# Leaky ReLU of the second layer's attention scores, rebuilt on the scalar engine inside a hand-timed multi-graph schedule

A Trainium2 kernel in Tile, reviewed for correctness before it was run.

## The reference

~~~python
import numpy as np
import jax
import jax.numpy as jnp
def _softmax(x, axis=-1):
    return jax.nn.softmax(x, axis=axis)
def _gelu(x):
    return jax.nn.gelu(x, approximate=True)
def _silu(x):
    return jax.nn.silu(x)
def _sigmoid(x):
    return jax.nn.sigmoid(x)
def _layernorm(x, axis=-1, eps=1e-5):
    m = jnp.mean(x, axis=axis, keepdims=True)
    v = jnp.var(x, axis=axis, keepdims=True)
    return (x - m) / jnp.sqrt(v + eps)
def _scatter_add(tgt, idx, src, axis=0):
    return tgt.at[idx].add(src)
def _segment_sum(src, seg, n):
    return jax.ops.segment_sum(src, seg, n)
kernel_name = 'mk_adj_seq_d2_adj_256_7a4ec2'
def setup_inputs(seed: int = 0):
    np.random.seed(seed)
    _w = jnp.asarray
    def _rec_inputs():
        import jax
        import jax.numpy as jnp
        _gk = jax.random.key(seed)
        x = -0.0005207 + 1.001 * jax.random.normal(jax.random.fold_in(_gk, 1), (64, 256, 256), jnp.float32)
        _a = jax.random.bernoulli(jax.random.fold_in(_gk, 2), 0.015625, (64, 256, 256))
        _a = jnp.logical_or(_a, jnp.swapaxes(_a, -1, -2))
        _a = jnp.logical_or(_a, jnp.eye(256, dtype=bool))
        adj = _a.astype(jnp.int32)
        return x, adj
    x, adj = _rec_inputs()
    def _L0_gnn_setup():
        import jax, jax.numpy as jnp
        import numpy as np
        B, N, D = (8, 1024, 256)
        H = 8
        DH = D // H
        R = 4
        FF = 1024
        EPS = 1e-05
        def _lin(k, fan_in, shape):
            return jax.random.normal(k, shape, jnp.float32) * (1.0 / np.sqrt(fan_in))
        def _ln(x, g, b):
            m = x.mean(-1, keepdims=True)
            v = ((x - m) ** 2).mean(-1, keepdims=True)
            return (x - m) * jax.lax.rsqrt(v + EPS) * g + b
        key = jax.random.key(seed)
        ks = jax.random.split(key, 16)
        src = jax.random.normal(ks[0], (B, N, D), jnp.float32)
        adj_matrix = jax.random.randint(ks[1], (B, N, N), 0, 5, dtype=jnp.int32)
        Wq = _lin(ks[2], D, (D, D))
        bq = jnp.zeros((D,), jnp.float32)
        Wk = _lin(ks[3], D, (D, D))
        bk = jnp.zeros((D,), jnp.float32)
        Wv = _lin(ks[4], D, (R, D, D))
        bv = jnp.zeros((R, D), jnp.float32)
        Wo = _lin(ks[5], D, (D, D))
        bo = jnp.zeros((D,), jnp.float32)
        W1 = _lin(ks[6], D, (D, FF))
        b1 = jnp.zeros((FF,), jnp.float32)
        W2 = _lin(ks[7], FF, (FF, D))
        b2 = jnp.zeros((D,), jnp.float32)
        g1 = jnp.ones((D,), jnp.float32)
        beta1 = jnp.zeros((D,), jnp.float32)
        g2 = jnp.ones((D,), jnp.float32)
        beta2 = jnp.zeros((D,), jnp.float32)
        return dict(src=src, adj_matrix=adj_matrix, Wq=Wq, bq=bq, Wk=Wk, bk=bk, Wv=Wv, bv=bv, Wo=Wo, bo=bo, W1=W1, b1=b1, W2=W2, b2=b2, g1=g1, beta1=beta1, g2=g2, beta2=beta2)
    _L0_gnn_all = _L0_gnn_setup()
    _L0_gnn_in = {k: v for k, v in _L0_gnn_all.items() if k in ('Wq', 'bq', 'Wk', 'bk', 'Wv', 'bv', 'Wo', 'bo', 'W1', 'b1', 'W2', 'b2', 'g1', 'beta1', 'g2', 'beta2', )}
    del _L0_gnn_all
    def _L1_gnn_setup():
        import jax, jax.numpy as jnp
        import numpy as np
        ALPHA = 0.2
        EPS = 1e-05
        NEG = -9000000000000000.0
        H, DH = (8, 32)
        def _layernorm(x, g, b):
            mu = jnp.mean(x, axis=-1, keepdims=True)
            var = jnp.mean(jnp.square(x - mu), axis=-1, keepdims=True)
            return (x - mu) * jax.lax.rsqrt(var + EPS) * g + b
        key = jax.random.key(seed)
        ks = jax.random.split(key, 6)
        w, n, d = (4, 2048, 256)
        feats = jax.random.normal(ks[0], (w, n, d), dtype=jnp.float32)
        adj = jax.random.randint(ks[1], (w, n, n), 0, 2, dtype=jnp.int32)
        adj = adj.at[:, jnp.arange(n), jnp.arange(n)].set(1)
        s = 0.06
        Wq = jax.random.normal(ks[2], (d, H * DH), dtype=jnp.float32) * s
        Wk = jax.random.normal(ks[3], (d, H * DH), dtype=jnp.float32) * s
        Wv = jax.random.normal(ks[4], (d, H * DH), dtype=jnp.float32) * s
        Wffn = jax.random.normal(ks[5], (H * DH, H * DH + d), dtype=jnp.float32) * 0.05
        g1 = jnp.ones((H * DH,), jnp.float32)
        b1 = jnp.zeros((H * DH,), jnp.float32)
        g2 = jnp.ones((H * DH,), jnp.float32)
        b2 = jnp.zeros((H * DH,), jnp.float32)
        return {'features': feats, 'adj': adj, 'Wq': Wq, 'Wk': Wk, 'Wv': Wv, 'Wffn': Wffn, 'g1': g1, 'b1': b1, 'g2': g2, 'b2': b2}
    _L1_gnn_all = _L1_gnn_setup()
    _L1_gnn_in = {k: v for k, v in _L1_gnn_all.items() if k in ('Wq', 'Wk', 'Wv', 'Wffn', 'g1', 'b1', 'g2', 'b2', )}
    del _L1_gnn_all
    return {
        "x": x,
        "adj": adj,
        "L0_gnn_Wq": _L0_gnn_in["Wq"],
        "L0_gnn_bq": _L0_gnn_in["bq"],
        "L0_gnn_Wk": _L0_gnn_in["Wk"],
        "L0_gnn_bk": _L0_gnn_in["bk"],
        "L0_gnn_Wv": _L0_gnn_in["Wv"],
        "L0_gnn_bv": _L0_gnn_in["bv"],
        "L0_gnn_Wo": _L0_gnn_in["Wo"],
        "L0_gnn_bo": _L0_gnn_in["bo"],
        "L0_gnn_W1": _L0_gnn_in["W1"],
        "L0_gnn_b1": _L0_gnn_in["b1"],
        "L0_gnn_W2": _L0_gnn_in["W2"],
        "L0_gnn_b2": _L0_gnn_in["b2"],
        "L0_gnn_g1": _L0_gnn_in["g1"],
        "L0_gnn_beta1": _L0_gnn_in["beta1"],
        "L0_gnn_g2": _L0_gnn_in["g2"],
        "L0_gnn_beta2": _L0_gnn_in["beta2"],
        "L1_gnn_Wq": _L1_gnn_in["Wq"],
        "L1_gnn_Wk": _L1_gnn_in["Wk"],
        "L1_gnn_Wv": _L1_gnn_in["Wv"],
        "L1_gnn_Wffn": _L1_gnn_in["Wffn"],
        "L1_gnn_g1": _L1_gnn_in["g1"],
        "L1_gnn_b1": _L1_gnn_in["b1"],
        "L1_gnn_g2": _L1_gnn_in["g2"],
        "L1_gnn_b2": _L1_gnn_in["b2"],
    }
def reference(x, adj, L0_gnn_Wq, L0_gnn_bq, L0_gnn_Wk, L0_gnn_bk, L0_gnn_Wv, L0_gnn_bv, L0_gnn_Wo, L0_gnn_bo, L0_gnn_W1, L0_gnn_b1, L0_gnn_W2, L0_gnn_b2, L0_gnn_g1, L0_gnn_beta1, L0_gnn_g2, L0_gnn_beta2, L1_gnn_Wq, L1_gnn_Wk, L1_gnn_Wv, L1_gnn_Wffn, L1_gnn_g1, L1_gnn_b1, L1_gnn_g2, L1_gnn_b2):
    import jax
    import jax.numpy as jnp
    def _L0_gnn_ref(src, adj_matrix, Wq, bq, Wk, bk, Wv, bv, Wo, bo, W1, b1, W2, b2, g1, beta1, g2, beta2):
        import jax, jax.numpy as jnp
        import numpy as np
        B, N, D = (8, 1024, 256)
        H = 8
        DH = D // H
        R = 4
        FF = 1024
        EPS = 1e-05
        def _lin(k, fan_in, shape):
            return jax.random.normal(k, shape, jnp.float32) * (1.0 / np.sqrt(fan_in))
        def _ln(x, g, b):
            m = x.mean(-1, keepdims=True)
            v = ((x - m) ** 2).mean(-1, keepdims=True)
            return (x - m) * jax.lax.rsqrt(v + EPS) * g + b
        Bb, Nn, Dm = src.shape
        h, dh = (H, Dm // H)
        q = (src @ Wq + bq).reshape(Bb, Nn, h, dh).transpose(0, 2, 1, 3)
        k = (src @ Wk + bk).reshape(Bb, Nn, h, dh).transpose(0, 2, 1, 3)
        scores = jnp.einsum('bhid,bhjd->bhij', q, k) / np.sqrt(dh)
        attn = jax.nn.softmax(scores, axis=-1)
        out = jnp.zeros_like(q)
        for r in range(Wv.shape[0]):
            v_r = (src @ Wv[r] + bv[r]).reshape(Bb, Nn, h, dh).transpose(0, 2, 1, 3)
            mask = (adj_matrix == r)[:, None]
            out = out + jnp.einsum('bhij,bhjd->bhid', attn * mask, v_r)
        attn_out = out.transpose(0, 2, 1, 3).reshape(Bb, Nn, Dm) @ Wo + bo
        x = _ln(src + attn_out, g1, beta1)
        ff = jax.nn.gelu(x @ W1 + b1, approximate=False) @ W2 + b2
        return _ln(x + ff, g2, beta2)
    def _L1_gnn_ref(features, adj, Wq, Wk, Wv, Wffn, g1, b1, g2, b2):
        import jax, jax.numpy as jnp
        import numpy as np
        ALPHA = 0.2
        EPS = 1e-05
        NEG = -9000000000000000.0
        H, DH = (8, 32)
        def _layernorm(x, g, b):
            mu = jnp.mean(x, axis=-1, keepdims=True)
            var = jnp.mean(jnp.square(x - mu), axis=-1, keepdims=True)
            return (x - mu) * jax.lax.rsqrt(var + EPS) * g + b
        w, n, d = features.shape
        def heads(x):
            return x.reshape(w, n, H, DH).transpose(0, 2, 1, 3)
        q = heads(features @ Wq)
        k = heads(features @ Wk)
        v = heads(features @ Wv)
        e = jnp.einsum('whqd,whkd->whqk', q, k)
        e = jnp.where(e >= 0, e, ALPHA * e)
        attn = jax.nn.softmax(jnp.where(adj[:, None] > 0, e, NEG), axis=-1)
        h = jnp.einsum('whqk,whkd->whqd', attn, v)
        h = h.transpose(0, 2, 1, 3).reshape(w, n, H * DH)
        out = _layernorm(h, g1, b1)
        out = jnp.concatenate([out, features], axis=-1) @ Wffn.T
        out = _layernorm(out, g2, b2)
        return out + features
    x = _L0_gnn_ref(x, adj, L0_gnn_Wq, L0_gnn_bq, L0_gnn_Wk, L0_gnn_bk, L0_gnn_Wv, L0_gnn_bv, L0_gnn_Wo, L0_gnn_bo, L0_gnn_W1, L0_gnn_b1, L0_gnn_W2, L0_gnn_b2, L0_gnn_g1, L0_gnn_beta1, L0_gnn_g2, L0_gnn_beta2)
    x = _L1_gnn_ref(x, adj, L1_gnn_Wq, L1_gnn_Wk, L1_gnn_Wv, L1_gnn_Wffn, L1_gnn_g1, L1_gnn_b1, L1_gnn_g2, L1_gnn_b2)
    return x
~~~

## The kernel before

This version passed the check below.

Parts that the change does not touch are left out, as marked.

~~~python
import math
from contextlib import ExitStack
import concourse.bass as bass
import concourse.tile as tile
from concourse import mybir
from concourse.masks import make_identity
from concourse._compat import with_exitstack
F32 = mybir.dt.float32
I32 = mybir.dt.int32
AF = mybir.ActivationFunctionType
ALU = mybir.AluOpType
AX = mybir.AxisListType
PSUM = bass.MemoryType.PSUM
EPS = 1e-5
ALPHA = 0.2
NEG = -9000000000000000.0
LOWEST = -3.0e38
LIMIT = 1.0e30
P = 128
D = 256
H, DH = 8, 32
KC = 2
NT = 2
HG = 2
HEAD, TAIL = 2, 3
HPG = 4
SCALE = 1.0 / math.sqrt(DH)
# ... lines 28 to 33 left out
def in_order(programs, starts, period, first, last):
    ops = []
    for g, p in enumerate(programs):
        edge = first[g] if g < len(first) else last[g - len(programs)] if g >= len(programs) - len(last) else None
        at = edge or [starts[o.name] for o in p]
        ops += [(round(g * period + t, 3), o) for t, o in zip(at, p)]
    return [o for _, o in sorted(ops, key=lambda x: x[0])]
TAGS = {
    "xT": ([KC, D], F32, 1),
# ... lines 43 to 75 left out
COLS = (
# ... lines 77 to 79 left out
ROWS = (
# ... lines 81 to 83 left out
PARTS = {"o0": ["o0/0", "o0/1"], "o1": ["o1/0", "o1/1"], "hT": [f"hT/{f}" for f in range(0, 8, 2)]}
STRIPS = ("pk0", "pk1", "pq1", "pwo", "pv1", "pva0",)
PERIOD = 50.00
STARTS = {
# ... lines 88 to 113 left out
FIRST = [
# ... lines 115 to 180 left out
LAST = [
# ... lines 182 to 243 left out
def fast_path(nc, tc, a, out, bad):
    x_d, xT_d, adjT_d = a["x"], a["xT"], a["adjT"]
    B = x_d.shape[0]
    FF = a["L0_gnn_W1"].shape[1]
    FC = FF // P
    with ExitStack() as ctx:
        const = ctx.enter_context(tc.tile_pool(name="const", bufs=1))
        work = ctx.enter_context(tc.tile_pool(name="work", bufs=1))
        ps = ctx.enter_context(tc.tile_pool(name="ps", bufs=1, space=PSUM))
        far = ctx.enter_context(tc.tile_pool(name="far", bufs=1, space=bass.MemoryType.DRAM))
        ctx.enter_context(tc.manual_schedule())
        def weight(name, chunks, n=D):
            return const.tile([P, chunks, n], F32, name=name)
        wq0, wk0, wo = weight("wq0", KC), weight("wk0", KC), weight("wo", KC)
        wv0 = const.tile([P, KC, 2, D], F32, name="wv0")
# ... lines 259 to 261 left out
        cols = const.tile([P, a["cols"].shape[1]], F32, name="cols")
        rows = const.tile([P, len(ROWS) - 2, D], F32, name="rows")
# ... lines 264 to 276 left out
        bf = const.tile([P, D], F32, name="bf")
        HF = FF // 2
        w1t = const.tile([P, 3, HF], F32, name="w1t")
        w2t = const.tile([P, 3, 4, P], F32, name="w2t")
        ones = const.tile([P, P], F32, name="ones")
        nc.vector.memset(ones, 1.0)
        mean_w = const.tile([P, P], F32, name="mean_w")
        nc.vector.memset(mean_w, 1.0 / D)
        neg_half = const.tile([P, NT], F32, name="neg_half")
        nc.vector.memset(neg_half, -0.5)
        eps, zero = const.tile([P, NT], F32, name="eps"), const.tile([P, NT], F32, name="zero")
        nc.vector.memset(eps, EPS)
        nc.vector.memset(zero, 0.0)
        half = const.tile([P, 1], F32, name="half")
        nc.vector.memset(half, -0.5)
        ident = const.tile([P, P], F32, name="ident")
        make_identity(nc, ident)
        FLAGS = 13
        flags = const.tile([P, B, FLAGS], F32, name="flags")
        junk = const.tile([P, NT * D], mybir.dt.bfloat16, name="junk")
# ... lines 297 to 300 left out
        def at_(g, name):
            key = (g, name)
            if key not in tiles:
# ... lines 304 to 307 left out
                tiles[key] = pool.tile(
# ... lines 309 to 312 left out
        def program(g):
# ... lines 314 to 327 left out
            def load(name, ap):
                op("SP", [], [name], lambda: nc.sync.dma_start(out=T(name), in_=ap))
            def strips(dst):
                width = DH if dst in STRIPS else P
# ... lines 332 to 408 left out
            def stats(src, n, part=None, scaled=False):
                part = part or (lambda t: T(src)[:, t, :])
                def emit():
                    for t in range(NT):
# ... lines 413 to 422 left out
                op("DVE", [src], [f"mv{n}:mv", f"st{n}:st"], emit)
                op("POOL", [f"mv{n}"], [f"rs{n}:rs", f"ve{n}:ve", *extra], emit_rs)
            def normalise(src, n, dst):
                def emit():
# ... lines 427 to 440 left out
            def rows_op(dst, src, other, alu, also=()):
                name = dst.partition(":")[0]
                op("POOL", [src, *also], [dst], lambda: nc.gpsimd.tensor_tensor(T(name), T(src), spread(other), alu))
            def score(q, k, hg, n):
                def emit():
                    s, qT, kT = [T(f"s{n}{hg}{pair}") for pair in range(2)], T(q), T(k)
                    for c in range(NT):
                        for j in range(HPG):
# ... lines 449 to 452 left out
                            )
                op("PE", [q, k], [f"s{n}{hg}{pair}:s" for pair in range(2)], emit)
                for t in ("e", "m", "es"):
                    for pair in range(2):
                        tags[f"{t}{n}{hg}{pair}"] = t
            def exps(src, dst, scale, pair, flag):
                def emit():
                    kw = {} if flag is None else dict(accum_out=flags[:, g, flag : flag + 1])
                    nc.scalar.activation(T(dst), T(src), AF.Exp, scale=scale, **kw)
                op("ACT", [src], [dst], emit, flag is not None)
            def without_edges(src, dst, pair):
                op(
                    "DVE", [src, "neg"], [dst],
                    lambda: nc.vector.tensor_tensor(
                        T(dst), T(src), T("neg")[:, None].to_broadcast([P, 2, NT, D]), ALU.add
                    ),
                )
            def weighted(parts, sums, dst):
                def emit():
                    po = T(dst)
                    for n, (v, e) in enumerate(parts):
                        for c in range(NT):
                            for j in range(HPG):
# ... lines 476 to 478 left out
                                )
                    chunks = [lambda j, c=c: T(f"{e}{j // 2}")[:, j % 2, c, :] for c in range(NT)]
                    if sums is not None:
                        chunks = [lambda j: T(f"{sums}{j // 2}")[:, j % 2, :]]
                    for c, es in enumerate(chunks):
                        for j in range(HPG):
# ... lines 485 to 489 left out
            def divide(hg, n):
                po, rd, o = f"po{n}{hg}", f"rd{n}{hg}", f"o{n}"
                op("DVE", [po], [f"{rd}:rd"], lambda: nc.vector.reciprocal(T(rd), T(po)[:, 1, :]))
                op(
                    "DVE", [po, rd], [f"{o}/{hg}"],
                    lambda: nc.vector.tensor_tensor(T(o)[:, hg, :], T(po)[:, 0, :], T(rd), ALU.mult),
                )
                f = 9 + HG * n + hg
                op(
                    "DVE", [po], [],
                    lambda: nc.vector.tensor_reduce(flags[:, g, f : f + 1], T(po)[:, 1, :], AX.X, ALU.min),
                    True,
                )
            def halves_added(eng, e, dst, pair):
                on = nc.vector if eng == "DVE" else nc.gpsimd
                op(
                    eng, [e], [dst],
                    lambda: on.tensor_tensor(T(dst), T(e)[:, :, 0, :], T(e)[:, :, 1, :], ALU.add),
                )
            def copy_act(src, dst):
                name = dst.partition(":")[0]
                op("ACT", [src], [dst], lambda: nc.scalar.copy(T(name), T(src)))
            def combos(src, dst):
                def emit():
# ... lines 514 to 518 left out
                    nc.gpsimd.tensor_tensor(s[:, 3], a12, s[:, 1], ALU.subtract)
                op("POOL", [src], [f"{dst}:S"], emit)
            def products(name, banks, mult, whole, sums, weights, keep, add, q):
                X, Y, W = banks
# ... lines 523 to 525 left out
                def multiply(bank, k, first):
                    op("PE", [*(whole if k in (1, 2, 4) else sums)[k], weights], [bank], lambda: mult(bank_of(bank), k, first))
                multiply(X, 1, True)
                multiply(W, 2, True)
# ... lines 530 to 548 left out
            if g == 0:
# ... lines 550 to 569 left out
                op(
                    "SP", [], ["shifts:z"],
                    lambda: nc.sync.dma_start(
                        out=T("shifts").rearrange("p r d -> p (r d)"),
                        in_=a["rows"][len(ROWS) - 2 :].rearrange("r d -> (r d)").partition_broadcast(P),
# ... lines 575 to 616 left out
                    for c in range(KC):
                        nc.vector.tensor_tensor(wf[:, c, :], wf[:, c, :], T("pmean")[:, 0, :], ALU.subtract)
                op("DVE", ["c_wv01", "c_rows0"], ["c_wv"], emit_difference)
                op("DVE", ["c_rows1", "shifts"], ["c_shifts"], emit_shifts)
                op("DVE", ["c_cols"], ["wide:rd"], emit_wide)
                op("PE", ["wide", "c_wfT"], ["pbf:g"], emit_bf)
                op("DVE", ["pbf"], ["c_scaled"], emit_scaled)
                op("PE", ["c_scaled"], ["pmean:g"], emit_mean)
                op("DVE", ["pmean"], ["c_wf"], emit_centred)
            load("xT", xT_d[g].rearrange("(c p) n -> p c n", p=P))
            load("res", x_d[g].rearrange("(t p) d -> p t d", p=P))
            load("adj", adjT_d[g].rearrange("(t p) n -> p t n", p=P))
            op(
                "POOL", ["adj"], ["neg"],
                lambda: nc.gpsimd.tensor_scalar(T("neg"), T("adj"), -1.0, -NEG, ALU.add, ALU.mult),
            )
            op(
                "ACT", ["adj"], [],
                lambda: nc.scalar.activation(
                    junk, T("adj").rearrange("p t n -> p (t n)"), AF.Square, bias=half,
                    accum_out=flags[:, g, 8:9],
                ),
                True,
            )
            rows_op("res", "res", bo, ALU.add, ["c_rows0"])
            linear_T(wq0, "xT", "pq0", ["c_wq0"])
            with_bias_act("pq0", "q0", bq)
            tags.update(q0="q", k0="k", q1="q", k1="k", v0="v", o0="oT", o1="oT", hT="hT")
            linear_T(wk0, "xT", "pk0", ["c_wk0"])
            with_bias_act("pk0", "k0", bk)
            for t in range(NT):
                def emit_v(t=t):
                    pv, s = T(f"pva{t}"), T("xT")
                    for c in range(KC):
                        for r in strips(f"pva{t}"):
                            nc.tensor.matmul(
                                pv[r].rearrange("p r d -> p (r d)"),
                                lhsT=s[:, c, t * P + r.start : t * P + r.stop],
                                rhs=wv0[:, c].rearrange("p r d -> p (r d)"), start=(c == 0), stop=(c == KC - 1),
                            )
                op("PE", ["xT", "c_wv"], [f"pva{t}:g"], emit_v)
                op(
                    "DVE", [f"pva{t}", "c_wv"], [f"v0/{t}"],
                    lambda t=t: nc.vector.tensor_tensor(
                        T("v0")[:, t].rearrange("p r d -> p (r d)"), T(f"pva{t}").rearrange("p r d -> p (r d)"),
                        bv, ALU.add,
                    ),
                )
            for hg in range(HG):
                score("q0", "k0", hg, 0)
                for pair in range(2):
                    exps(f"s0{hg}{pair}", f"e0{hg}{pair}", SCALE, pair, 2 * hg + pair)
                    without_edges(f"s0{hg}{pair}", f"m0{hg}{pair}", pair)
                    exps(f"m0{hg}{pair}", f"m0{hg}{pair}", SCALE, pair, None)
                    halves_added("POOL", f"e0{hg}{pair}", f"es0{hg}{pair}", pair)
                head = lambda j, hg=hg: slice((hg * HPG + j) * DH, (hg * HPG + j + 1) * DH)
                op(
                    "PE", ["v0/0", "v0/1", *(f"{t}0{hg}{p}" for t in ("e", "m", "es") for p in range(2))], [f"po0{hg}:g"],
                    weighted(
                        [
                            (lambda c, j, head=head: T("v0")[:, c, 0, head(j)], f"e0{hg}"),
                            (lambda c, j, head=head: T("v0")[:, c, 1, head(j)], f"m0{hg}"),
                        ],
                        f"es0{hg}", f"po0{hg}",
                    ),
                )
                divide(hg, 0)
            linear([("o0", c, wo[:, c, :]) for c in range(KC)], "pwo", ["c_wo"])
            add_dve("pwo", "pwo", "res")
            stats("pwo", 0, scaled=True)
            normalise_act("pwo", 0, "y0")
            y0r = turn("y0")
            with_gain(y0r, "y0T:yT", g10c, be10c)
            rows_op("r1:res", "y0", g10, ALU.mult, ["c_rows1"])
            rows_op("r1", "r1", be10, ALU.add, ["c_shifts"])
            combos("y0T", "y0S")
            def mult_h(bank, k, first):
                y, s = T("y0T"), T("y0S")
                mov = operand(k, y[:, 0, :P], y[:, 1, :P], y[:, 1, P:], [s[:, i] for i in range(4)])
                w = {1: w1[:, 0, :HF], 2: w1[:, 1, :HF], 3: w1[:, 1, HF:], 4: w1t[:, 2], 5: w1t[:, 0], 6: w1t[:, 1], 7: w1[:, 0, HF:]}[k]
                out_ = bank.rearrange("p x n -> p (x n)")
                for f in range(4):
                    nc.tensor.matmul(
                        out_[:, f * P : (f + 1) * P], lhsT=w[:, f * P : (f + 1) * P], rhs=mov,
                        start=(first and f == 0), stop=(f == 3), skip_group_check=True,
                    )
            def quarter(tile_, block):
                t, f = int(block[0]) - 1, 4 * (int(block[1]) - 1)
                return tile_[:, f : f + 4, t * P : (t + 1) * P]
            def keep_h(block, bank, dst):
                name = dst.partition(":")[0]
                op("ACT", [bank], [dst], lambda: nc.scalar.copy(T(name), bank_of(bank).rearrange("p x n -> p (x n)")))
            def gelu_h(blocks):
                def emit():
                    t, f0 = int(blocks[0][0]) - 1, 4 * (int(blocks[0][1]) - 1)
                    c = slice(0, 2 * P) if len(blocks) == 2 else slice(t * P, (t + 1) * P)
                    for f in range(f0, f0 + 4):
                        h = T("hT")[:, f, c]
                        nc.scalar.activation(h, h, AF.Gelu, bias=b1[:, f : f + 1])
                names = [f"hT/{b}" for b in blocks]
                op("ACT", [*names, "c_cols"], names, emit)
            def add_h(block, q, bank):
                if q is None:
                    def emit():
                        for f in range(4):
                            nc.scalar.activation(
                                T("hT")[:, f, P:], bank_of(bank).rearrange("p x n -> p (x n)")[:, f * P : (f + 1) * P], AF.Gelu, bias=b1[:, f : f + 1]
                            )
                    op("ACT", [bank, "c_cols"], [f"hT/{block}"], emit)
                    return
                op(
                    "DVE", [q, bank], [f"hT/{block}"],
                    lambda: nc.vector.tensor_tensor(
                        quarter(T("hT"), block), T(q).rearrange("p (f n) -> p f n", f=4),
                        bank_of(bank).rearrange("p x (f n) -> p (x f) n", n=P), ALU.add,
                    ),
                )
            products("h", ("hX", "hY", "hW"), mult_h, always("y0T"), always("y0S"), "c_w1s", keep_h, add_h, "Q")
            gelu_h(["11"])
            gelu_h(["12", "22"])
            def hs(dst, i, parts, aa, bb, alu):
                def emit():
                    h, s = T("hT"), T("hS")
                    A = {"11": h[:, :4, :P], "12": h[:, 4:, :P], "21": h[:, :4, P:], "22": h[:, 4:, P:], "1": s[:, 0], "2": s[:, 1], "4": s[:, 2]}
                    nc.gpsimd.tensor_tensor(A[dst.partition("/")[2]], A[aa], A[bb], alu)
                op("POOL", parts, [dst], emit)
            tags["hS"] = "hS"
            allh = lambda b: [f"hT/{b}"]
            hs("hS/1", 0, [*allh("21"), *allh("22")], "21", "22", ALU.add)
            hs("hS/2", 1, ["hS/1", *allh("11")], "1", "11", ALU.subtract)
            hs("hT/21", None, ["hT/11", "hT/21"], "11", "21", ALU.subtract)
            hs("hS/4", 2, ["hS/2", *allh("12")], "12", "2", ALU.subtract)
            def mult_z(bank, k, first):
                h, s = T("hT"), T("hS")
                a_ = operand(k, h[:, :4, :P], h[:, 4:, :P], h[:, 4:, P:], [s[:, 0], s[:, 1], h[:, :4, P:], s[:, 2]])
                w = {1: w2[:, :4, :P], 2: w2[:, 4:, :P], 3: w2[:, 4:, P:], 4: w2t[:, 2], 5: w2t[:, 0], 6: w2t[:, 1], 7: w2[:, :4, P:]}[k]
                for f in range(4):
                    nc.tensor.matmul(bank[:, 0, :P], lhsT=a_[:, f, :], rhs=w[:, f, :], start=(first and f == 0), stop=(f == 3), skip_group_check=True)
            def rq(block):
                t, n = int(block[0]) - 1, int(block[1]) - 1
                return slice(n * P, (n + 1) * P), t
            def keep_z(block, bank, dst):
                name = dst.partition(":")[0]
                c, t = rq(block)
                op("DVE", [bank, "r1"], [dst], lambda: nc.vector.tensor_tensor(T(name)[:, :P], bank_of(bank)[:, 0, :P], T("r1")[:, t, c], ALU.add))
            def add_z(block, q, bank):
                c, t = rq(block)
                tags["z1"] = "z"
                if q is None:
                    op("DVE", [bank, "r1"], [f"z1/{block}"], lambda: nc.vector.tensor_tensor(T("z1")[:, t, c], bank_of(bank)[:, 0, :P], T("r1")[:, t, c], ALU.add))
                else:
                    op("DVE", [bank, q], [f"z1/{block}"], lambda: nc.vector.tensor_tensor(T("z1")[:, t, c], bank_of(bank)[:, 0, :P], T(q)[:, :P], ALU.add))
            whole = {1: allh("11"), 2: allh("12"), 4: allh("22")}
            sums_ = {3: ["hS/4"], 5: ["hS/1"], 6: ["hS/2"], 7: allh("21")}
            products("z", ("zX", "zY", "zW"), mult_z, whole, sums_, "c_w2s", keep_z, add_z, "Qz")
            zsrc = "z1"
            stats(zsrc, 1, scaled=True)
            normalise_act(zsrc, 1, "y1")
            y1r = turn("y1")
            with_gain(y1r, "y1T:yT", g20c, be20c)
            rows_op("x2", "y1", g20, ALU.mult, ["c_rows1"])
            rows_op("x2", "x2", be20, ALU.add, ["c_shifts"])
            linear_T(wq1, "y1T", "pq1", ["c_wq1"])
            copy_act("pq1", "q1")
            linear_T(wk1, "y1T", "pk1", ["c_wk1"])
            copy_act("pk1", "k1")
            linear([("y1T", c, wv1[:, c, :]) for c in range(KC)], "pv1", ["c_wv1"])
            copy_act("pv1", "v1:res")
            linear([("y1T", c, wf[:, KC + c, :]) for c in range(KC)], "pwb", ["c_wfT"])
            add_dve("pwb", "zb", spread(bf), ["c_wf"])
            for hg in range(HG):
                score("q1", "k1", hg, 1)
                for pair in range(2):
                    e_, m_ = f"e1{hg}{pair}", f"m1{hg}{pair}"
                    without_edges(f"s1{hg}{pair}", e_, pair)
                    def emit_positive(hg=hg, pair=pair, m_=m_):
                        nc.scalar.activation(T(m_), T(f"s1{hg}{pair}"), AF.Relu, scale=1.0 / ALPHA - 1.0)
                    def emit_leaky(e_=e_, m_=m_):
                        nc.gpsimd.tensor_tensor(T(e_), T(e_), T(m_), ALU.add)
                    def emit_leaky_dve(e_=e_):
                        nc.vector.scalar_tensor_tensor(T(e_), T(e_), ALPHA, T(e_), ALU.mult, ALU.max)
                    if alone and pair == 0:
                        op("DVE", [e_], [e_], emit_leaky_dve)
                        exps(e_, e_, 1.0, pair, 4 + 2 * hg + pair)
                        continue
                    op("ACT", [f"s1{hg}{pair}"], [m_], emit_positive)
                    op("POOL", [e_, m_], [e_], emit_leaky)
                    exps(e_, e_, ALPHA, pair, 4 + 2 * hg + pair)
                    if not alone:
                        halves_added("POOL", e_, f"es1{hg}{pair}", pair)
                head = lambda j, hg=hg: slice((hg * HPG + j) * DH, (hg * HPG + j + 1) * DH)
                op(
                    "PE", ["v1", *(f"{t}1{hg}{p}" for t in ("e", "es")[: 1 if alone else 2] for p in range(2))],
                    [f"po1{hg}:g"],
                    weighted(
                        [(lambda c, j, head=head: T("v1")[:, c, head(j)], f"e1{hg}")],
                        None if alone else f"es1{hg}", f"po1{hg}",
                    ),
                )
                divide(hg, 1)
            o1r = turn("o1")
            stats(o1r, 2, lambda t: T(o1r)[:, t] if at_end else T(o1r)[:, :, t])
            linear([("o1", c, wf[:, c, :]) for c in range(KC)], "pwa", ["c_wf"])
            def emit_z():
                for t in range(NT):
                    nc.vector.scalar_tensor_tensor(
                        T("pwa")[:, t, :].rearrange("p (x n) -> p x n", x=2), T("pwa")[:, t, :].rearrange("p (x n) -> p x n", x=2), T("rs2")[:, t : t + 1],
                        T("zb")[:, t, :].rearrange("p (x n) -> p x n", x=2),
                        ALU.mult, ALU.add,
                    )
            op("DVE", ["pwa", "rs2", "zb"], ["pwa"], emit_z)
            stats("pwa", 3)
            def emit_centred_out():
                for t in range(NT):
                    nc.vector.scalar_tensor_tensor(
                        T("pwa")[:, t, :], T("pwa")[:, t, :], T("mv3")[:, t, 0:1], g21, ALU.subtract, ALU.mult
                    )
            def emit_scaled_out():
                for t in range(NT):
                    nc.vector.scalar_tensor_tensor(
                        T("y2")[:, t, :], T("pwa")[:, t, :], T("rs3")[:, t : t + 1], T("x2")[:, t, :],
                        ALU.mult, ALU.add,
                    )
            op("DVE", ["pwa", "mv3", "c_rows1"], ["pwa"], emit_centred_out)
            op("DVE", ["pwa", "rs3", "x2"], ["y2:y"], emit_scaled_out)
            op(
                "SP", ["y2"], [],
                lambda: nc.sync.dma_start(out=out[g].rearrange("(t p) d -> p t d", p=P), in_=T("y2")),
            )
            return ops
        held = const.tile([P, FLAGS + 1], F32, name="held")
        all_held = const.tile([P, 1], F32, name="all_held")
        def compare(dst, src):
            nc.vector.tensor_scalar(dst[:, :, :8], src[:, :, :8], LIMIT, None, ALU.is_lt)
            nc.vector.tensor_scalar(dst[:, :, 8:9], src[:, :, 8:9], 0.25 * NT * D, None, ALU.is_equal)
            nc.vector.tensor_scalar(dst[:, :, 9:], src[:, :, 9:], 1.0 / LIMIT, None, ALU.is_gt)
        def check_most():
            most = flags[:, : B - 1]
            compare(most, most)
            nc.vector.tensor_reduce(held[:, FLAGS:], most.rearrange("p b f -> p (b f)"), AX.X, ALU.min)
        def check_last():
            compare(held[:, None, :FLAGS], flags[:, B - 1 :])
            nc.vector.tensor_reduce(all_held, held, AX.X, ALU.min)
            pt = ps.tile([P, 2, NT, D], F32, tag="s_0", bufs=1, name="pheld")[:, 0]
            nc.tensor.matmul(pt[:1, 0, :1], lhsT=all_held, rhs=ones[:, :1], start=True, stop=True)
            return pt
        warm = ps.tile([P, 2, D], F32, tag="g_0", bufs=1, name="warm")
        for _ in range(9):
            nc.tensor.matmul(warm[:, 0, :P], lhsT=ones, rhs=mean_w, start=True, stop=True)
        ops = in_order([program(g) for g in range(B)], STARTS, PERIOD, FIRST, LAST)
        most = sum(o.flag for o in ops if o.g < B - 1)
        rest = sum(o.flag for o in ops if o.g == B - 1)
        failed = None
        for o in ops:
            for name in (k.partition("/")[0] for k in (*o.reads, *o.writes)):
                if tags.get(name) in TAGS:
                    at_(o.g, name)
            o.emit()
            if o.flag and o.g < B - 1:
                most -= 1
                if most == 0:
                    check_most()
            elif o.flag:
                rest -= 1
            if o.flag and most == 0 and rest == 0:
                verdict = check_last()
            if o.g == B - 1 and o.name == "rs3":
                assert most == 0 and rest == 0
                nc.vector.tensor_scalar(bad, verdict[:1, 0, :1], -1.0, float(P), ALU.mult, ALU.add)
                failed = nc.values_load(bad[0:1, 0:1])
        return failed
@with_exitstack
def general_path(ctx, nc, tc, a, out):
    x_d, adj_d = a["x"], a["adj"]
    B, N = x_d.shape[0], x_d.shape[1]
    R = a["L0_gnn_Wv"].shape[0]
    FF = a["L0_gnn_W1"].shape[1]
    FC = FF // P
    const = ctx.enter_context(tc.tile_pool(name="c_const", bufs=1))
    gp = ctx.enter_context(tc.tile_pool(name="c_graph", bufs=1))
    ps = ctx.enter_context(tc.tile_pool(name="c_ps", bufs=2, space=PSUM))
    ident = const.tile([P, P], F32, name="c_ident")
    make_identity(nc, ident)
    neg_half = const.tile([P, NT], F32, name="c_neg_half")
    nc.vector.memset(neg_half, -0.5)
    def weight(name, ap, chunks):
        t = const.tile([P, chunks, ap.shape[1]], F32, name=name)
        nc.sync.dma_start(out=t, in_=ap.rearrange("(c p) n -> p c n", p=P))
        return t
    def column(name, ap, chunks):
        t = const.tile([P, chunks], F32, name=name)
        nc.sync.dma_start(out=t, in_=ap.rearrange("(c p) -> p c", p=P))
        return t
    def rows(name, ap):
        t = const.tile([P, ap.shape[0]], F32, name=name)
        nc.sync.dma_start(out=t, in_=ap.partition_broadcast(P))
        return t
    bq = column("c_bq", a["L0_gnn_bq"], KC)
    bk = column("c_bk", a["L0_gnn_bk"], KC)
    wq0 = weight("c_wq0", a["L0_gnn_Wq"], KC)
    wk0 = weight("c_wk0", a["L0_gnn_Wk"], KC)
    wv0 = const.tile([P, KC, R, D], F32, name="c_wv0")
    for r in range(R):
        nc.sync.dma_start(out=wv0[:, :, r, :], in_=a["L0_gnn_Wv"][r].rearrange("(c p) n -> p c n", p=P))
    bv = rows("c_bv", a["L0_gnn_bv"].rearrange("r d -> (r d)"))
    bo = rows("c_bo", a["L0_gnn_bo"])
    wo = weight("c_wo", a["L0_gnn_Wo"], KC)
    g10, be10 = rows("c_g10", a["L0_gnn_g1"]), rows("c_be10", a["L0_gnn_beta1"])
    w1 = weight("c_w1", a["L0_gnn_W1"], KC)
    b1 = column("c_b1", a["L0_gnn_b1"], FC)
    w2 = weight("c_w2", a["L0_gnn_W2"], FC)
    b2 = rows("c_b2", a["L0_gnn_b2"])
    g20, be20 = rows("c_g20", a["L0_gnn_g2"]), rows("c_be20", a["L0_gnn_beta2"])
    wq1 = weight("c_wq1", a["L1_gnn_Wq"], KC)
    wk1 = weight("c_wk1", a["L1_gnn_Wk"], KC)
    wv1 = weight("c_wv1", a["L1_gnn_Wv"], KC)
    wf = weight("c_wf", a["WffnT"], 2 * KC)
    g11, be11 = rows("c_g11", a["L1_gnn_g1"]), rows("c_be11", a["L1_gnn_b1"])
    g21, be21 = rows("c_g21", a["L1_gnn_g2"]), rows("c_be21", a["L1_gnn_b2"])
    def bank(name):
        return ps.tile([P, 2, N], F32, tag="bank", name=name)
    def spread(v):
        return v[:, None, :].to_broadcast([P, NT, D])
    def transposed(src, name):
        dst = gp.tile([P, KC, N], F32, tag=name, name=f"c_{name}")
        pt = bank(f"c_p{name}")
        for c in range(KC):
            for t in range(NT):
                nc.tensor.transpose(pt[:, c, t * P : (t + 1) * P], src[:, t, c * P : (c + 1) * P], ident)
        nc.scalar.copy(dst, pt)
        return dst
    def linear_T(w, srcT, name):
        pt = bank(name)
        for o in range(KC):
            for c in range(KC):
                nc.tensor.matmul(
                    pt[:, o, :], lhsT=w[:, c, o * P : (o + 1) * P], rhs=srcT[:, c, :],
                    start=(c == 0), stop=(c == KC - 1),
                )
        return pt
    def linear(parts, name):
        pt = bank(name)
        for t in range(NT):
            for n, (sT, w) in enumerate(parts):
                nc.tensor.matmul(
                    pt[:, t, :], lhsT=sT[:, t * P : (t + 1) * P], rhs=w, start=(n == 0), stop=(n == len(parts) - 1)
                )
        return pt
    def layernorm(z, gain, shift, name):
        st = gp.tile([P, NT, nc.vector.BN_STATS_DIM], F32, tag="c_st", name=f"c_st_{name}")
        mv = gp.tile([P, NT, nc.vector.BN_AGGR_DIM], F32, tag="c_mv", name=f"c_mv_{name}")
        for t in range(NT):
            nc.vector.bn_stats(st[:, t, :], z[:, t, :])
            nc.vector.bn_aggr(mv[:, t, :], st[:, t, :])
        ve = gp.tile([P, NT], F32, tag="c_ve", name=f"c_ve_{name}")
        nc.vector.tensor_scalar(ve, mv[:, :, 1], EPS, None, ALU.add)
        rs = gp.tile([P, NT], F32, tag="c_rs", name=f"c_rs_{name}")
        nc.gpsimd.tensor_tensor(rs, ve, neg_half, ALU.pow)
        y = gp.tile([P, NT, D], F32, tag=name, name=f"c_{name}")
        for t in range(NT):
            nc.vector.tensor_scalar(y[:, t, :], z[:, t, :], mv[:, t, 0:1], rs[:, t : t + 1], ALU.subtract, ALU.mult)
        nc.gpsimd.tensor_tensor(y, y, spread(gain), ALU.mult)
        nc.gpsimd.tensor_tensor(y, y, spread(shift), ALU.add)
        return y
    def softmax(qT, kT, hg, off, name):
        e = gp.tile([P, HPG, NT, N], F32, tag="c_e", name=f"c_e_{name}")
        mx = gp.tile([P, HPG, NT], F32, tag="c_mx", name=f"c_mx_{name}")
        nm = gp.tile([P, HPG, NT], F32, tag="c_nm", name=f"c_nm_{name}")
        sums = gp.tile([P, HPG, NT], F32, tag="c_sums", name=f"c_sums_{name}")
        rd = gp.tile([P, HPG, NT], F32, tag="c_rd", name=f"c_rd_{name}")
        for j in range(HPG):
            pt = bank(f"c_s_{name}_{j}")
            r = slice(j * DH, (j + 1) * DH)
# ... lines 990 to 995 left out
            else:
                nc.vector.tensor_tensor(e[:, j], pt, off, ALU.add)
                nc.vector.scalar_tensor_tensor(e[:, j], e[:, j], ALPHA, e[:, j], ALU.mult, ALU.max)
            nc.vector.tensor_reduce(mx[:, j, :], e[:, j], AX.X, ALU.max)
        nc.vector.tensor_scalar(nm, mx, -1.0, None, ALU.mult)
# ... lines 1001 to 1028 left out
    with tc.For_i(0, B, 1) as g:
        xt = gp.tile([P, NT, D], F32, tag="c_x", name="c_x")
        nc.sync.dma_start(out=xt, in_=x_d[bass.ds(g, 1)].rearrange("b (t p) d -> p (b t) d", p=P))
        at = gp.tile([P, NT, N], I32, tag="c_adj", name="c_adj")
        nc.sync.dma_start(out=at, in_=adj_d[bass.ds(g, 1)].rearrange("b (t p) n -> p (b t) n", p=P))
        adjf = gp.tile([P, NT, N], F32, tag="c_adjf", name="c_adjf")
        nc.gpsimd.tensor_copy(adjf, at)
        off = gp.tile([P, NT, N], F32, tag="c_off", name="c_off")
# ... lines 1037 to 1039 left out
        qT = gp.tile([P, KC, N], F32, tag="c_qT", name="c_q0")
# ... lines 1041 to 1043 left out
        kT = gp.tile([P, KC, N], F32, tag="c_kT", name="c_k0")
# ... lines 1045 to 1047 left out
        res = gp.tile([P, NT, D], F32, tag="c_res", name="c_res0")
        nc.gpsimd.tensor_tensor(res, xt, spread(bo), ALU.add)
        v0 = gp.tile([P, NT, R, D], F32, tag="c_v0", name="c_v0")
# ... lines 1051 to 1063 left out
        oT = gp.tile([P, KC, N], F32, tag="c_oT", name="c_oT0")
        for hg in range(HG):
            e = softmax(qT, kT, hg, None, f"a{hg}")
            parts = []
            for j in range(HPG):
                pt = attention_T(e, j, f"a{hg}")
                m = gp.tile([P, R, NT, N], F32, tag="c_m", name=f"c_m_{hg}_{j}", bufs=HPG)
# ... lines 1071 to 1076 left out
        z = gp.tile([P, NT, D], F32, tag="c_z", name="c_z0")
        nc.vector.tensor_tensor(z, pt, res, ALU.add)
        x1 = layernorm(z, g10, be10, "x1")
        res = gp.tile([P, NT, D], F32, tag="c_res", name="c_res1")
        nc.gpsimd.tensor_tensor(res, x1, spread(b2), ALU.add)
        x1T = transposed(x1, "x1T")
        hT = gp.tile([P, FC, N], F32, tag="c_hT", name="c_hT")
# ... lines 1084 to 1094 left out
        z = gp.tile([P, NT, D], F32, tag="c_z", name="c_z1")
# ... lines 1096 to 1098 left out
        qT = gp.tile([P, KC, N], F32, tag="c_qT", name="c_q1")
        nc.vector.tensor_copy(qT, linear_T(wq1, x2T, "c_pq1"))
        kT = gp.tile([P, KC, N], F32, tag="c_kT", name="c_k1")
        nc.scalar.copy(kT, linear_T(wk1, x2T, "c_pk1"))
        v1 = gp.tile([P, NT, D], F32, tag="c_v1", name="c_v1")
        nc.scalar.copy(v1, linear([(x2T[:, c, :], wv1[:, c, :]) for c in range(KC)], "c_pv1"))
        oT = gp.tile([P, KC, N], F32, tag="c_oT", name="c_oT1")
        for hg in range(HG):
            e = softmax(qT, kT, hg, off, f"b{hg}")
            parts = []
            for j in range(HPG):
                m = gp.tile([P, NT, N], F32, tag="c_n", name=f"c_n_{hg}_{j}", bufs=HPG)
# ... lines 1111 to 1121 left out
        z = gp.tile([P, NT, D], F32, tag="c_z", name="c_z3")
# ... lines 1123 to 1126 left out
def both_paths(nc, tc, a, out):
    with ExitStack() as ctx:
        ctx.enter_context(nc.allow_non_contiguous_dma(reason="bias vectors onto partitions, once"))
        keep = ctx.enter_context(tc.tile_pool(name="keep", bufs=1))
        bad = keep.tile([1, 1], I32, name="bad")
# ... lines 1132 to 1134 left out
_OUT = "out_dram"
def kernel(**inputs):
# ... lines 1137 to 1148 left out
    for name, v in inputs.items():
        v = np.ascontiguousarray(v)
        arrays[f"{name}_dram"] = v
        aps[name] = nc.dram_tensor(f"{name}_dram", v.shape, mybir.dt.from_np(v.dtype), kind="ExternalInput").ap()
    out = nc.dram_tensor(_OUT, inputs["x"].shape, F32, kind="ExternalOutput").ap()
# ... lines 1154 to 1158 left out
~~~

## The change

The second layer's leaky ReLU used a scaled Relu on ScalarE into a scratch tile, an add on GpSimd, and an Exp with scale `ALPHA`. The new code applies `AF.Prelu` with `alpha=ALPHA` in place on the masked scores, then takes a plain Exp. This removes one GpSimd pass over 1024 elements per partition and the scratch tile for each head pair. The rest of the attention is unchanged.

~~~diff
--- before.py
+++ after.py
@@ -798,11 +798,10 @@
                     if alone and pair == 0:
                         op("DVE", [e_], [e_], emit_leaky_dve)
                         exps(e_, e_, 1.0, pair, 4 + 2 * hg + pair)
                         continue
-                    op("ACT", [f"s1{hg}{pair}"], [m_], emit_positive)
-                    op("POOL", [e_, m_], [e_], emit_leaky)
-                    exps(e_, e_, ALPHA, pair, 4 + 2 * hg + pair)
+                    op("ACT", [e_], [e_], lambda e_=e_: nc.scalar.activation(T(e_), T(e_), AF.Prelu, alpha=ALPHA))
+                    exps(e_, e_, 1.0, pair, 4 + 2 * hg + pair)
                     if not alone:
                         halves_added("POOL", e_, f"es1{hg}{pair}", pair)
                 head = lambda j, hg=hg: slice((hg * HPG + j) * DH, (hg * HPG + j + 1) * DH)
                 op(
~~~

## The check

The check is the build for the chip, then a run in the instruction-level simulator with its race detector on. The run must end, and the outputs must be finite and agree with the reference within bounds. The ways it can end:

A. it passes
B. a data race: two accesses to the same memory (SBUF, PSUM or DRAM) that nothing orders, a PSUM bank conflict among them
C. a semaphore race: a wait that different increments can meet, or an increment or clear that is not ordered with a wait and can change what the wait sees
D. deadlock or hang: instructions wait on each other for ever, whether the build finds the cycle, the simulator stops, or the run times out
E. NaN or inf turns up in an output or on the way
F. wrong values: finite, but they differ from the reference by more than the check allows
G. a read of memory that was never written or still holds another tile's data, or an access out of bounds
H. the build refuses the kernel: no space, an operand or instruction that the hardware rules do not allow, or a check of the builder such as low-precision accumulation
I. the chip stops the program with an error

## The review, before the run

**Arithmetic.** The old form is exp(0.2·(s + neg + 4·relu(s))). The new form is exp(prelu(s + neg)). On an edge `neg` is 0 and the two agree. Off an edge Prelu gives about -1.8e15 and Exp gives 0. The scale change from `ALPHA` to 1.0 is right and matches the `alone` branch. Safe.

**Operands.** `T(e_)` is an fp32 SBUF tile, and in-place ScalarE use already occurs in `exps(m, m)`. The lambda binds `e_` as a default. The `m1..` tiles are no longer named here, so `at_` does not create them. The Trainium skill's "ScalarE activation tables" page names Prelu among the back end's functions. A missing simulator implementation is a small risk.

**Order inside one program.** The list order is masked add, Prelu, Exp, halves, which is correct. Emission does not follow list order, though. `in_order` sorts every op by time, and `tc.manual_schedule()` is entered.

**Middle graphs.** Times come from `starts[o.name]`. The naming code is hidden. `e1..` was written three times (DVE, POOL, ACT) and is still written three times (DVE, ACT, ACT). A per-name counter would still resolve. An engine-based name would raise a KeyError.

**First and last graphs (least trusted).** These use `FIRST` and `LAST` through `at = edge or [...]` and `zip(at, p)`, so times are assigned by position. The change removes one op per non-`alone` pair, and neither table is edited. `zip` drops the surplus silently. Every op after the first removed one therefore takes the time of an earlier op.

Let T0 be the hg 0 score's time. The old order and times were:
- pair 0: masked add T1, Relu T2, leaky T3, Exp T4, halves T5
- pair 1: the same five ops at T6 to T10
- `po` T11, `rd` T12, `o` T13 and the flag T14
- the hg 1 score at T15

The new assignment is:
- Pair 0 is Prelu T2, Exp T3, halves T4. Relu formerly needed only the score, so even T2 after T1 is not guaranteed.
- Pair 1's masked add gets T5 and its Prelu gets T6. T5 was pair 0's halves, behind leaky and Exp. T6 was pair 1's masked add, ready straight after the score. Very likely T6 < T5, so Prelu is emitted before the op that fills its tile.
- The hg 1 score gets T13, its masked add T14, and its Prelu T15. T15 was the old score, which would normally precede `po` at T11. Prelu then comes before both its masked add and its score.
- After hg 1 the shift is four positions. `turn`, the statistics, `pwa` and `emit_z` all take wrong times. In `LAST` the shift is present too, and smaller only where `alone` is true.

**Slots and PSUM.** Tags such as `s_0` and `g_0` appear with `bufs=1`. An `s` tile is 4 KiB, or two PSUM banks, and the Trainium skill's "PSUM" page gives eight banks per partition, so few slots exist. Pair 1's masked add is the last reader of `s101` and moves several microseconds later, from T6 to T5. `po`, `turn` and `pwa` also change creation order against other graphs' tiles. A later tile's first write can now be emitted before the last access to the slot's previous tile. It then waits for a release that sits behind it in engine order. For PE against PE this is a self-wait, and the build reports it. The hand-timed programs (`FIRST` and `LAST`) give many chances for this.

If the slots happen to survive, the Prelu of graph 0 reads an `e` slot that was never written for this tile and still holds an earlier one.

**Flags.** The flag count is unchanged. `assert most == 0 and rest == 0` at `rs3` probably still holds, because the shifted flags mostly move earlier.

**Races.** Synchronisation is derived from emission order, so a bare data race is unlikely.

Chances: A 5%, B 2%, C 1%, D 43%, E 5%, F 6%, G 28%, H 9%, I 1%.

Forecast: D

## The result

The version deadlocked.

~~~text
DeadlockException: Deadlock detected!
Tile xT_5_1333 (needed by I-1334, InstDMACopy from kernel.py::329) is waiting for a slot of tag 'xT_0' of pool 'work' (bufs=1); all of that tag's slots are held by xT_4_1120.
Tile po11_0_1242 (needed by I-1243, InstMatmult from kernel.py::476) is waiting for a slot of tag 'g_2' of pool 'ps' (bufs=1); all of that tag's slots are held by zW_1_1202.
If the tiles on a line above must be live at the same time, raise bufs= for their tag or give some of them another tag.
  line 1153, in kernel: with tile.TileContext(nc) as tc:
~~~

## Why

The cause is one removed list entry per replaced head pair, combined with times that are handed out by position.

For the first and last graphs, `in_order` takes `at = edge or [...]` and pairs it with the program by `zip(at, p)`. Graph 0 meets `g < len(first)`, so it uses `FIRST[0]`. The change turns the two ops `emit_positive` and `emit_leaky` into one Prelu op. Neither `FIRST` nor `LAST` is edited. `zip` accepts the shorter program silently, and every op after the first removal takes the time of an earlier op.

**The shift of `po11`.** The name reads as `po{n}{hg}` with n = 1, hg = 1, and the suffix as the graph, so `po11_0` belongs to graph 0. The ops just before it in the old list were the masked add, Relu, leaky add, Exp and, unless `alone` is true, halves of pair 1. If `alone` is false for graph 0, four ops ahead of `po11` are gone. `po11` then takes the old time of pair 1's Relu, which needed only the score. If `alone` is true, two are gone and it takes the leaky add's time. Either way its matmuls are emitted before the point where they used to be.

**What did not move.** In each program the `z` products come before the second layer's scores, so graph 1's `zW` ops keep their positions. The `xT` loads and their readers lie earlier still. Of the four tiles in the message, only `po11_0` was displaced.

**The cycle.** By their numbers the code order is `xT_4_1120`, `zW_1_1202`, `po11_0_1242`, `xT_5_1333`. In both message lines the holder comes first and the waiter later.
- `po11_0` needs slot `g_2` at I-1243, a PE matmul, and `zW_1` still holds it.
- `zW_1` is freed only after all its accesses. Those are PE products and the ops that drain the bank.
- Under `manual_schedule()` the engines are taken to follow emission order; its code is not shown. At least one remaining access must sit on PE behind I-1243, or wait for work that does. The slot is therefore never freed.
- `xT_5` waits for the readers of `xT_4`. These are graph 4's `linear_T` and `emit_v` matmuls, all on PE. This line fits a consequence of the blocked PE rather than a second fault.

**Repair (none shown).** Delete the Relu's time from every `FIRST` and `LAST` entry for each replaced pair, and let Prelu take the old leaky-add time. The leaky add ran after the masked add, whereas the Relu did not have to. Add `assert len(at) == len(p)` beside the `zip`. This restores `po11` to its old place, so it removes the cause and does not merely hide the message. Raising `bufs=` for `g_2`, as the message suggests, would at best silence that line, if PSUM has the room. The shifted order would still be able to emit a Prelu before its masked add. Not run.

The Prelu arithmetic and the change of Exp scale from `ALPHA` to 1.0 have nothing to do with the deadlock.

**Not settled.** The time tables and the lines that choose the index in `g_2` are left out. If that index rotates in emission order, `po11_0` may have had another slot before the change. Which access of `zW_1` closes the cycle is not shown. Dropping the `m1..` tiles may also shift the `m` slots, so the repaired version could need more. Whether the simulator accepts Prelu was never reached.

## On a chip

The build stops here, so nothing reached a chip. Were the same order emitted with its slot waits, PE would wait for a release that depends on its own later work, and the kernel would hang. This rests on the tool message and on the Trainium skill's "Debugging Trainium Hangs" page, which names unsatisfiable dependencies as a cause of hangs.

## The review in hindsight

The forecast was right, and the deciding step was sound: "`zip` drops the surplus silently. Every op after the first removed one therefore takes the time of an earlier op." The review then carried this to slots: "A later tile's first write can now be emitted before the last access to the slot's previous tile." It also listed `po` among the tiles whose creation order changes and named PE against PE as the case that the build reports.

One flaw stands out. Its worked slot example is the release of `s101`, said to move "several microseconds later, from T6 to T5". No table shown gives those times. The listed times stop at the Prelu of hg 1. Carried on to the second `po`, they give the old Relu time of pair 1 where `alone` is false. Comparing that with the unshifted `z` products of the next graph is the step toward the pair of tiles that the tool named, but it needs the time tables and the slot choice, which are left out.

## What to carry to other kernels

When ops are added to or removed from a list whose times come from a table by position, check that the table has the same length and that each entry still belongs to its op, because `zip` drops the rest without a word. When an op moves earlier in a hand-ordered schedule, check for each slot it takes that every access to the slot's previous tile is emitted before it. A rewrite with correct arithmetic can still deadlock tiles far from the edited lines.
